# A change to a kernel

A Trainium2 kernel in Tile for eight cores. Each change is traced through the code before it is run; then its result is given, and at the end why.

## The reference

~~~python
import numpy as np
import jax
import jax.numpy as jnp
def _softmax(x, axis=-1):
    return jax.nn.softmax(x, axis=axis)
def _gelu(x):
    return jax.nn.gelu(x, approximate=True)
def _silu(x):
    return jax.nn.silu(x)
def _sigmoid(x):
    return jax.nn.sigmoid(x)
def _layernorm(x, axis=-1, eps=1e-05):
    m = jnp.mean(x, axis=axis, keepdims=True)
    v = jnp.var(x, axis=axis, keepdims=True)
    return (x - m) / jnp.sqrt(v + eps)
def _scatter_add(tgt, idx, src, axis=0):
    return tgt.at[idx].add(src)
def _segment_sum(src, seg, n):
    return jax.ops.segment_sum(src, seg, n)
kernel_name = 'mk_prb_d1_jaxref_r4_805a1b'
def setup_float32(seed: int=0):
    np.random.seed(seed)
    _w = jnp.asarray
    def _L0_attn_setup():
        import jax, jax.numpy as jnp
        import numpy as np
        E, H, W = (256, 16, 64)
        D = E // H
        def _rmsnorm(t, w):
            eps = jnp.finfo(t.dtype).eps
            return t * jax.lax.rsqrt(jnp.mean(t * t, axis=-1, keepdims=True) + eps) * w
        key = jax.random.key(0)
        ks = jax.random.split(key, 11)
        B, T = (2, 512)
        s = 1.0 / np.sqrt(E)
        return {'x': jax.random.normal(ks[0], (B, T, E), jnp.float32), 'wq': jax.random.normal(ks[1], (E, E), jnp.float32) * s, 'bq': jnp.zeros((E,), jnp.float32), 'wk': jax.random.normal(ks[2], (E, E), jnp.float32) * s, 'bk': jnp.zeros((E,), jnp.float32), 'wv': jax.random.normal(ks[3], (E, E), jnp.float32) * s, 'bv': jnp.zeros((E,), jnp.float32), 'wo': jax.random.normal(ks[4], (E, E), jnp.float32) * s, 'bo': jnp.zeros((E,), jnp.float32), 'qn_w': jnp.ones((D,), jnp.float32), 'kn_w': jnp.ones((D,), jnp.float32)}
    _L0_attn_in = _L0_attn_setup()
    def _L0_ffn_setup():
        import jax, jax.numpy as jnp
        import numpy as np
        B, T, D, FF, E, TOP_K = (8, 512, 256, 1024, 8, 2)
        key = jax.random.key(0)
        kx, kr, k1, k2 = jax.random.split(key, 4)
        x = jax.random.normal(kx, (B, T, D), dtype=jnp.float32)
        Wr = jax.random.normal(kr, (E, D), dtype=jnp.float32) * 0.02
        W1 = jax.random.normal(k1, (E, D, FF), dtype=jnp.float32) * 0.02
        W2 = jax.random.normal(k2, (E, FF, D), dtype=jnp.float32) * 0.02
        return {'x': x, 'Wr': Wr, 'W1': W1, 'W2': W2}
    _L0_ffn_in = _L0_ffn_setup()
    _d = {'L0_attn_x': _L0_attn_in['x'], 'L0_attn_wq': _L0_attn_in['wq'], 'L0_attn_bq': _L0_attn_in['bq'], 'L0_attn_wk': _L0_attn_in['wk'], 'L0_attn_bk': _L0_attn_in['bk'], 'L0_attn_wv': _L0_attn_in['wv'], 'L0_attn_bv': _L0_attn_in['bv'], 'L0_attn_wo': _L0_attn_in['wo'], 'L0_attn_bo': _L0_attn_in['bo'], 'L0_attn_qn_w': _L0_attn_in['qn_w'], 'L0_attn_kn_w': _L0_attn_in['kn_w'], 'L0_ffn_Wr': _L0_ffn_in['Wr'], 'L0_ffn_W1': _L0_ffn_in['W1'], 'L0_ffn_W2': _L0_ffn_in['W2']}
    _x0 = _d['L0_attn_x']
    _d['L0_attn_x'] = jax.random.normal(jax.random.fold_in(jax.random.key(0), 1), (8, 1024, 256), dtype=_x0.dtype)
    del _x0
    return _d
def reference_float32(L0_attn_x, L0_attn_wq, L0_attn_bq, L0_attn_wk, L0_attn_bk, L0_attn_wv, L0_attn_bv, L0_attn_wo, L0_attn_bo, L0_attn_qn_w, L0_attn_kn_w, L0_ffn_Wr, L0_ffn_W1, L0_ffn_W2):
    def _L0_attn_ref(x, wq, bq, wk, bk, wv, bv, wo, bo, qn_w, kn_w):
        import jax, jax.numpy as jnp
        import numpy as np
        E, H, W = (256, 16, 64)
        D = E // H
        def _rmsnorm(t, w):
            eps = jnp.finfo(t.dtype).eps
            return t * jax.lax.rsqrt(jnp.mean(t * t, axis=-1, keepdims=True) + eps) * w
        B, T, _ = x.shape
        q = (x @ wq + bq).reshape(B, T, H, D).transpose(0, 2, 1, 3)
        k = (x @ wk + bk).reshape(B, T, H, D).transpose(0, 2, 1, 3)
        v = (x @ wv + bv).reshape(B, T, H, D).transpose(0, 2, 1, 3)
        q = _rmsnorm(q, qn_w)
        k = _rmsnorm(k, kn_w)
        scores = jnp.einsum('bhqd,bhkd->bhqk', q, k) / jnp.sqrt(jnp.float32(D))
        row = jnp.arange(T)[:, None]
        col = jnp.arange(T)[None, :]
        invalid = (col > row) | (row - col >= W)
        neg_inf = jnp.float32(-jnp.inf)
        scores = jnp.where(invalid, neg_inf, scores)
        masked_attn = jnp.where(invalid, 0.0, jax.nn.softmax(scores, axis=-1))
        gene_means = jnp.mean(jax.nn.sigmoid(masked_attn), axis=-1)
        denom = gene_means + 0.5
        sum_inv = jnp.sum(1.0 / denom, axis=2, keepdims=True)
        fitness = 1.0 / (denom * sum_inv)
        scores = scores + jnp.log(fitness)[..., None]
        attn = jax.nn.softmax(scores, axis=-1)
        out = jnp.einsum('bhqk,bhkd->bhqd', attn, v)
        out = out.transpose(0, 2, 1, 3).reshape(B, T, E)
        return out @ wo + bo
    def _L0_ffn_ref(x, Wr, W1, W2):
        import jax, jax.numpy as jnp
        import numpy as np
        B, T, D, FF, E, TOP_K = (8, 512, 256, 1024, 8, 2)
        Bs, Ts, Ds = x.shape
        Ne = Wr.shape[0]
        xf = x.reshape(-1, Ds)
        N = xf.shape[0]
        logits = xf @ Wr.T
        topk_vals, topk_idx = jax.lax.top_k(logits, TOP_K)
        w = jax.nn.softmax(topk_vals.astype(jnp.float32), axis=-1).astype(x.dtype)
        idx_flat = topk_idx.reshape(-1)
        w_flat = w.reshape(-1)
        sort_idx = jnp.argsort(idx_flat)
        rev = sort_idx // TOP_K
        sw = w_flat[sort_idx]
        perm = xf[rev]
        S = perm.shape[0]
        chunks = perm.reshape(Ne, S // Ne, Ds)
        h = jax.nn.gelu(jnp.einsum('ecd,edf->ecf', chunks, W1), approximate=False)
        eo = jnp.einsum('ecf,efd->ecd', h, W2).reshape(S, Ds)
        out = jnp.zeros((N, Ds), dtype=x.dtype).at[rev].add(eo * sw[:, None])
        return out.reshape(Bs, Ts, Ds)
    x = L0_attn_x
    xn = _layernorm(x, axis=-1)
    x = x + _L0_attn_ref(xn, L0_attn_wq, L0_attn_bq, L0_attn_wk, L0_attn_bk, L0_attn_wv, L0_attn_bv, L0_attn_wo, L0_attn_bo, L0_attn_qn_w, L0_attn_kn_w) + _L0_ffn_ref(xn, L0_ffn_Wr, L0_ffn_W1, L0_ffn_W2)
    return x
_drawn_inputs = setup_float32
def setup_float32(seed=0):
    import zlib
    import numpy as np
    out = dict(_drawn_inputs(seed))
    spreads = {'L0_attn_bq': (0.0, 0.479),
     'L0_attn_bk': (0.0, 0.8),
     'L0_attn_bv': (0.0, 0.1),
     'L0_attn_bo': (0.0, 0.1),
     'L0_attn_qn_w': (1.0, 0.6),
     'L0_attn_kn_w': (1.0, 0.2)}
    factors = {}
    for name, (base, spread) in spreads.items():
        noise = np.random.default_rng([zlib.crc32(name.encode()), seed]).standard_normal(out[name].shape)
        drawn = base * np.exp(spread * noise) if base else spread * noise
        out[name] = jnp.asarray(drawn.astype(out[name].dtype))
    for name, factor in factors.items():
        out[name] = (out[name] * factor).astype(out[name].dtype)
    return out
def setup_inputs():
    return {k: jnp.asarray(v).astype(jnp.bfloat16) for k, v in setup_float32(0).items()}
def reference(**inputs):
    out = reference_float32(**{k: v.astype(jnp.float32) for k, v in inputs.items()})
    return jax.tree.map(lambda v: v.astype(jnp.bfloat16), out)
~~~

## The kernel

This version passes the check below. Parts that the changes do not touch are left out, as marked.

~~~python
import numpy as np
from contextlib import ExitStack
from concourse import mybir, bass
from concourse.libnrt import PhysicalAddress, get_dma_mask_from_physical, logical_to_physical_core_id
BF = mybir.dt.bfloat16
F32 = mybir.dt.float32
I32 = mybir.dt.int32
U32 = mybir.dt.uint32
ACT = mybir.ActivationFunctionType
OP = mybir.AluOpType
AX = mybir.AxisListType
NT = (5, 3)
T0 = (0, 5)
ROWS = (1280, 768)
CAP = (384, 256)
GRID = (512, 256)
SAFE = 60.0
def input_shard_spec():
    return {"L0_attn_x": (("core_a", "core_b", "hbm"), None, None)}
def _consts():
    import ml_dtypes
    p = np.arange(128)
    ident = np.eye(128)
    upper = (p[:, None] < p[None, :]).astype(float)
    ones = np.ones((128, 128))
    blkA = np.zeros((128, 32))
    blkA[p, p // 16] = 1.0
    blkT = np.zeros((128, 128))
    for j in range(4):
        for h in range(8):
# ... lines 31 to 38 stand in the diff
    par = np.stack([(p // 16) % 2 == 0, (p // 16) % 2 == 1], 1).astype(float)
    eps = np.tile(np.array([1e-5, np.finfo(np.float32).eps]), (128, 1))
    cf = np.concatenate([rev, j2048, scanm, par, eps], 1).astype(np.float32)
    cfb = np.ascontiguousarray(cf).view(ml_dtypes.bfloat16)
    rk = (np.arange(8)[None, :] < np.arange(8)[:, None]).astype(np.float32)
    rk = np.repeat(rk[:, None, :], 128, 1)
    return np.concatenate([cb[:, 0:128], cfb, cb[:, 128:]], 1), cf.shape[1], np.ascontiguousarray(rk)
def kernel(tc, ins, outs):
    nc = tc.nc
    V, A, P, T, SP = nc.vector, nc.scalar, nc.gpsimd, nc.tensor, nc.sync
    with ExitStack() as es:
        es.enter_context(tc.manual_schedule(engines={mybir.EngineType.PE, mybir.EngineType.Activation, mybir.EngineType.DVE, mybir.EngineType.SP}))
        _body(tc, ins, outs, es, nc, V, A, P, T, SP)
def _body(tc, ins, outs, es, nc, V, A, P, T, SP):
    x = ins["L0_attn_x"]
    out = outs[0]
    W1 = ins["L0_ffn_W1"]
    W2 = ins["L0_ffn_W2"]
    G = [list(range(8))]
    cbn, ncf, rkn = _consts()
    cbd = nc.inline_tensor(cbn, name="cbd")
    rkd = nc.inline_tensor(rkn, name="rkd")
    cp = es.enter_context(tc.sbuf_pool(name="c", bufs=1))
# ... lines 62 to 78 stand in the diff
    xs = cp.tile([128, 8, 256], BF, name="xs")
    xv = x[0].rearrange("(t p) d -> p t d", p=128)
    c1 = 128 + 2 * ncf
    SP.dma_start(out=xs[:, 0:4, :], in_=xv[:, 0:4, :])
    A.dma_start(out=cb[:, 0:c1], in_=cbd[:, 0:c1])
    SP.dma_start(out=xs[:, 4:8, :], in_=xv[:, 4:8, :])
    wr = cp.tile([8, 256], BF, name="wr")
    A.dma_start(out=wr[:], in_=ins["L0_ffn_Wr"][:, :])
    SP.dma_start(out=cb[:, c1:], in_=cbd[:, c1:])
    wq = cp.tile([128, 4, 2, 256], BF, name="wq")
    vec = cp.tile([6, 128], BF, name="vec")
    qk_n = cp.tile([1, 32], BF, name="qk_n")
    bo = cp.tile([1, 256], BF, name="bo")
    rk = cp.tile([128, 8], F32, name="rk")
    for i, nm in enumerate(("wq", "wk", "wv", "wo")):
        SP.dma_start(out=wq[:, i], in_=ins["L0_attn_" + nm].rearrange("(k p) f -> p k f", p=128))
    for i, nm in enumerate(("bq", "bk", "bv")):
        A.dma_start(out=vec[2 * i:2 * i + 2, :], in_=ins["L0_attn_" + nm].rearrange("(g p) -> g p", p=128))
    SP.dma_start(out=qk_n[:, 0:16], in_=ins["L0_attn_qn_w"].rearrange("(o f) -> o f", o=1))
    SP.dma_start(out=qk_n[:, 16:32], in_=ins["L0_attn_kn_w"].rearrange("(o f) -> o f", o=1))
    SP.dma_start(out=bo[:], in_=ins["L0_attn_bo"].rearrange("(o f) -> o f", o=1))
    pid = SP.partition_id()
    SP.dma_start(out=rk[:], in_=rkd[bass.ds(pid, 1), :, :].rearrange("o p r -> p (o r)"))
    w1 = cp.tile([128, 16384], BF, name="w1")
    w2 = cp.tile([128, 16384], BF, name="w2")
    def load_w1(e, eng):
        eng.dma_start(out=w1[:, e * 2048:(e + 1) * 2048].rearrange("p (k f) -> p k f", k=2), in_=W1[e].rearrange("(k p) f -> p k f", p=128))
    def load_w2(e, eng):
        eng.dma_start(out=w2[:, e * 2048:(e + 1) * 2048].rearrange("p (k f) -> p k f", k=8), in_=W2[e].rearrange("(k p) f -> p k f", p=128))
# ... lines 108 to 129 stand in the diff
    for t in range(8):
# ... lines 131 to 168 stand in the diff
    oh = [cp.tile(S3, F32, name=f"oh{k}") for k in range(2)]
    lv = cp.tile([128, 2, 8], F32, name="lv")
    rm = cp.tile([128, 8], F32, name="rm")
    M = cp.tile([128, 8, 8], BF, name="M")
    Mp = cp.tile([128, 8, 8], BF, name="Mp")
    Mt = cp.tile([128, 2, 8], BF, name="Mt")
    cnt = cp.tile([128, 2, 8], F32, name="cnt")
    loff = cp.tile([128, 2, 8], F32, name="loff")
    cum = cp.tile([128, 8, 8], F32, name="cum")
    lpos = cp.tile([128, 2, 8], F32, name="lpos")
    sidx = cp.tile([128, 2, 8], I32, name="sidx")
    tmp2 = cp.tile([128, 2, 8, 8], F32, name="tmp2")
    V.memset(Mp[:], 0.0)
    def routing():
        V.tensor_tensor(tmp[:], mv[:, :, 0:1].to_broadcast(S3), pl[:, 64:72].unsqueeze(1).to_broadcast(S3), OP.mult)
        yield
        V.tensor_tensor(L[:], pl[:, 0:64].rearrange("p (t e) -> p t e", e=8), tmp[:], OP.subtract)
        yield
        for k in range(2):
            V.tensor_reduce(lv[:, k, :], L[:], AX.X, OP.max)
            yield
            V.tensor_tensor(tmp[:], L[:], lv[:, k, :].unsqueeze(2).to_broadcast(S3), OP.is_equal)
            yield
            V.tensor_tensor(tmp[:], tmp[:], rev.unsqueeze(1).to_broadcast(S3), OP.mult)
            yield
            V.tensor_reduce(rm[:], tmp[:], AX.X, OP.max)
            yield
            V.tensor_tensor(oh[k][:], rev.unsqueeze(1).to_broadcast(S3), rm[:].unsqueeze(2).to_broadcast(S3), OP.is_equal)
            yield
            if k == 0:
                V.scalar_tensor_tensor(L[:], oh[0][:], -1e30, L[:], OP.mult, OP.add)
                yield
        V.tensor_tensor(M[:], oh[0][:], oh[1][:], OP.add)
        yield
        for j in range(5):
            for h in range(2):
                t = T0[h] + j
                if j < NT[h]:
                    dst = Mp[:, t + 1, :] if j + 1 < NT[h] else Mt[:, h, :]
                    V.tensor_tensor(dst, Mp[:, t, :], M[:, t, :], OP.add)
            yield
        T.matmul(pc[:, 64:80], lhsT=ones, rhs=Mt[:].rearrange("p h e -> p (h e)"), start=True, stop=True)
        T.matmul(pc[:, 0:64], lhsT=upper, rhs=M[:].rearrange("p t e -> p (t e)"), start=True, stop=False)
        T.matmul(pc[:, 0:64], lhsT=ones, rhs=Mp[:].rearrange("p t e -> p (t e)"), start=False, stop=True)
        V.tensor_copy(cnt[:].rearrange("p h e -> p (h e)"), pc[:, 64:80])
        yield
        V.tensor_tensor_scan(loff[:].rearrange("p h e -> p (h e)"), scanm, cnt[:].rearrange("p h e -> p (h e)"), 0.0, OP.mult, OP.add)
        yield
        V.tensor_tensor(loff[:], loff[:], cnt[:], OP.subtract)
        yield
        for h in range(2):
            a, n = T0[h], NT[h]
            V.tensor_tensor(cum[:, a:a + n, :], pc[:, 8 * a:8 * (a + n)].rearrange("p (t e) -> p t e", e=8),
                            loff[:, h, :].unsqueeze(1).to_broadcast([128, n, 8]), OP.add)
        yield
        for k in range(2):
            V.tensor_tensor(tmp2[:, k], oh[k][:], cum[:], OP.mult)
        yield
        V.tensor_reduce(lpos[:], tmp2[:], AX.X, OP.add)
# ... lines 228 to 261 stand in the diff
    one1 = cp.tile([1, 1], F32, name="one1")
    V.memset(one1[:], 1.0)
    blkw = cp.tile([128, 2], F32, name="blkw")
    bnd = cp.tile([1, 2], F32, name="bnd")
    wt = cp.tile([128, 2, 8], F32, name="wt")
# ... lines 267 to 282 stand in the diff
        lr = ap.tile([128, 512], F32, name="lr", bufs=1)
        rr = ap.tile([128, 512], BF, name="rr", bufs=2)
        A.activation(lr[:], ss[:], ACT.Ln, bias=epsl[:, 1:2], scale=1.0 / 16)
        A.activation(rr[:], lr[:], ACT.Exp, scale=-0.5)
        sss[c] = rr
    def qk_norm(c):
        rr = sss[c]
        for j in (2, 3, 0, 1):
            g = j % 2
            bc = mid()
            T.matmul(bc[:], lhsT=blkT[32 * j:32 * j + 32, :], rhs=rr[32 * j:32 * j + 32, :], start=True, stop=True)
            if j >= 2:
                V.tensor_tensor(kT[:, g, 64 + c * 512:64 + (c + 1) * 512], qb[c, j][:], bc[:], OP.mult)
                yield
            else:
# ... lines 298 to 338 stand in the diff
        V.reciprocal(ri[:], pov[:, :, 16])
        yield
        aos[t] = ap.tile([128, 16, 16], BF, name="ao")
# ... lines 342 to 351 stand in the diff
        V.tensor_tensor(wt[:, 1, :], wt[:, 1, :], rstd[:], OP.mult)
        yield
        A.activation(wt[:, 1, :], wt[:, 1, :], ACT.Exp)
        V.tensor_scalar(wt[:, 0, :], wt[:, 1, :], 1.0, None, OP.add)
        yield
        V.reciprocal(wt[:, 0, :], wt[:, 0, :])
        yield
# ... lines 359 to 369 stand in the diff
            for k in range(2):
                src = xn[:, t, :] if h == 0 else sg[:, t - 5, k, :]
                i = P.indirect_dma_start(out=xsd[h][:, :], out_offset=bass.IndirectOffsetOnAxis(ap=sidx[:, k, t:t + 1], axis=0), in_=src, in_offset=None)
                tc.declare_no_dep(i.ins, group=f"scat{h}", reason="the rows of two scatters are disjoint")
                tc.add_to_no_dep_group(f"scat{h}", i.ins)
    allc = cp.tile([128, 8, 16], F32, name="allc")
    cre = cp.tile([128, 8, 8], F32, name="cre")
    tot = cp.tile([128, 8], F32, name="tot")
    base = cp.tile([128, 2, 8], F32, name="base")
    eoff = cp.tile([128, 8], F32, name="eoff")
    BT = cp.tile([128, 2, 9, 8], F32, name="BT")
    B = cp.tile([128, 2, 9], F32, name="B")
    w = cp.tile([128, 2, 8], F32, name="w")
    wc = cp.tile([128, 2, 8], F32, name="wc")
    tab = cp.tile([128, 2, 2, 8], I32, name="tab")
    def chunks():
        V.tensor_tensor(cre[:], allc[:, :, 0:8], allc[:, :, 8:16], OP.add)
        yield
        V.tensor_reduce(tot[:], cre[:].rearrange("p r e -> p e r"), AX.X, OP.add)
        V.tensor_tensor(cre[:], cre[:], rk[:].unsqueeze(2).to_broadcast([128, 8, 8]), OP.mult)
        yield
        V.tensor_reduce(base[:, 0, :], cre[:].rearrange("p r e -> p e r"), AX.X, OP.add)
        V.tensor_tensor_scan(eoff[:], scanm[:, 0:8], tot[:], 0.0, OP.mult, OP.add)
        yield
        V.tensor_tensor(eoff[:], eoff[:], tot[:], OP.subtract)
        yield
        V.tensor_tensor(base[:, 0, :], base[:, 0, :], eoff[:], OP.add)
        yield
        V.tensor_tensor(base[:, 1, :], base[:, 0, :], cnt[:, 0, :], OP.add)
        yield
        S9 = [128, 9, 8]
        for h in range(2):
            V.tensor_tensor(BT[:, h], j2048.unsqueeze(2).to_broadcast(S9), base[:, h, :].unsqueeze(1).to_broadcast(S9), OP.subtract)
        yield
        for h in range(2):
            V.scalar_tensor_tensor(BT[:, h], BT[:, h], 0.0, cnt[:, h, :].unsqueeze(1).to_broadcast(S9), OP.max, OP.min)
        yield
        V.tensor_reduce(B[:], BT[:], AX.X, OP.add)
        yield
        V.tensor_tensor(w[:], B[:, :, 1:9], B[:, :, 0:8], OP.subtract)
        V.tensor_copy(tab[:, 0], B[:, :, 0:8])
        yield
        for h in range(2):
            V.tensor_scalar(wc[:, h], w[:, h], 1.0, float(CAP[h]), OP.max, OP.min)
        yield
        V.tensor_copy(tab[:, 1], wc[:])
    def run(*gens):
        gens = list(gens)
        while gens:
            for g_ in list(gens):
                try:
# ... lines 421 to 479 stand in the diff
    for h in range(2):
        V.memset(xgT[h][:, :, ROWS[h]:], 0.0)
        n = ROWS[h] // 128
        ld = SP.dma_start(out=xg[h][:], in_=xsd[h][:, :].rearrange("(t p) d -> p t d", p=128))
        for c in range(0, n, 4):
            m = min(4, n - c)
            ps = midb()
            for k in range(2):
                for t in range(m):
                    T.transpose(ps[:, k * 512 + t * 128:k * 512 + (t + 1) * 128], xg[h][:, c + t, k * 128:(k + 1) * 128], ident)
            V.tensor_copy(xgT[h][:, :, c * 128:(c + m) * 128], ps[:].rearrange("p (k f) -> p k f", k=2)[:, :, 0:m * 128])
    srT = [T.shape_register(i) for i in range(4)]
    srA = [A.shape_register(i) for i in range(4)]
    slots = [(h, e) for h in range(2) for e in range(8)]
    state = {}
    def slot_pre(i):
        h, e = slots[i]
        cap, grid = CAP[h], GRID[h]
        cs = V.value_load(tab[0:1, 0, h, e:e + 1], min_val=0, max_val=ROWS[h])
        wp = T.value_load(tab[0:1, 1, h, e:e + 1], min_val=1, max_val=cap)
        wa = A.value_load(tab[0:1, 1, h, e:e + 1], min_val=1, max_val=cap)
        sr, sa = srT[i % 4], srA[i % 4]
        T.move_shape([sr], [[(1, wp)]])
        A.move_shape([sa], [[(1, wa), (grid, 1024 // grid)]])
        xc = wk.tile([128, 2, cap], BF, name=f"xc{h}")
        V.tensor_copy(xc[:], xgT[h][:, :, bass.ds(cs, cap)])
        hs = wk.tile([128, 8 * grid], BF, name="hs", tag="hs", padded_shape=[128, 4096])
        state[i] = (hs, cs, sr, sa, xc)
    def slot_w1(i):
        h, e = slots[i]
        cap, grid = CAP[h], GRID[h]
        hs, cs, sr, sa, xc = state[i]
        nb = 1024 // grid
        for f0 in range(0, 8, nb):
            ph = bigs[(f0 // nb) % 2]
            for f in range(nb):
                for k in range(2):
                    o = e * 2048 + k * 1024 + (f0 + f) * 128
                    T.matmul(ph[:, f * grid:f * grid + cap].shape_from_register(sr), lhsT=w1[:, o:o + 128],
                             rhs=xc[:, k, :].shape_from_register(sr), start=(k == 0), stop=(k == 1))
            A.activation(hs[:, f0 * grid:(f0 + nb) * grid].shape_from_register(sa), ph[:].shape_from_register(sa), ACT.Gelu)
# ... lines 521 to 523 left out
    def slot_w2(i):
# ... lines 525 to 527 left out
        for dk in range(2):
            if h == 0 or dk == 0:
                py = mid()
            o_ = 0 if h == 0 else dk * 256
            for f in range(8):
                o = e * 2048 + f * 256 + dk * 128
                T.matmul(py[:, o_:o_ + cap].shape_from_register(sr), lhsT=w2[:, o:o + 128], rhs=hs[:, f * grid:f * grid + cap].shape_from_register(sr), start=(f == 0), stop=(f == 7))
                if f == 3:
                    yield
            if h == 0:
                V.tensor_copy(yT[h][:, dk, bass.ds(cs, cap)], py[:, 0:cap])
            yield
        if h == 1:
            V.tensor_copy(yT[h][:, :, bass.ds(cs, cap)], py[:].rearrange("p (k f) -> p k f", k=2))
    def y_rows(h, c, m, ys):
        ps = midb()
        for t in range(m):
            for dk in range(2):
                T.transpose(ps[:, t * 256 + dk * 128:t * 256 + dk * 128 + 128], yT[h][:, dk, (c + t) * 128:(c + t + 1) * 128], ident)
        A.copy(ys.rearrange("p t d -> p (t d)"), ps[:, 0:m * 256])
    def part0_rows():
        for c in (0, 4, 8):
            m = min(4, 10 - c)
            ys = wk.tile([128, 4, 256], BF, name="ys")
            y_rows(0, c, m, ys[:, 0:m, :])
            SP.dma_start(out=ydr[c * 128:(c + m) * 128, :].rearrange("(t p) d -> p t d", p=128), in_=ys[:, 0:m, :])
    def rank_arm(i):
        for arm in tc.SwitchCoreId([mybir.EngineType.Pool]):
            r = arm.logical % 8
            p0 = logical_to_physical_core_id(arm.logical - r, arm.node_id_4, trn_type="TRN2")
            pa = PhysicalAddress.from_phys(p0, node_id=arm.node_id_4)
            mk = get_dma_mask_from_physical(arm.pa.phys, p0)
            if r == 0:
                n = 0
                for q in range(1, 8):
                    ph_ = logical_to_physical_core_id(arm.logical + q, arm.node_id_4, trn_type="TRN2")
                    n += bin(get_dma_mask_from_physical(ph_, p0)).count("1")
                cc.wait_inc(cc.sems[i], n, acquire=[recv[i][:]])
            else:
# ... lines 567 to 577 stand in the diff
            y = wk.tile([128, 256], BF, name=f"yg{k}", bufs=5)
            P.indirect_dma_start(out=y[:], out_offset=None, in_=ydr[:, :], in_offset=bass.IndirectOffsetOnAxis(ap=sidx[:, k, t:t + 1], axis=0))
# ... lines 580 to 589 stand in the diff
        if i < 15:
            slot_pre(i + 1)
        run(*([slot_w1(i)] if i < 16 else []), *([slot_w2(i - 1)] if i > 0 else []))
        if i == 8:
            part0_rows()
            ygs = [gather_tile(t) for t in range(5)]
        if i >= 11 and i < 16:
            combine_tile(i - 11, ygs[i - 11])
            rank_arm(i - 11)
            write_out(i - 11)
    ys1 = wk.tile([128, 6, 256], BF, name="ys1", bufs=1)
    y_rows(1, 0, 4, ys1[:, 0:4, :])
# ... lines 602 to 611 stand in the diff
~~~

## The check

Each version is built for the chip and then run in the instruction-level simulator with its race detector on. The run must end, and the outputs must be finite and agree with the reference within bounds. A version can fail by a data race, a semaphore race, a deadlock, NaN or inf, wrong values, a read of memory that it has not written, or a refusal by the build. The simulator fills memory that was never written with NaN and refuses most reads of bytes that still belong to an earlier tile. Tile gives a tile its slot at its first write; tiles of one tag take their slots in the order in which the code first writes them, while other ready work may be reordered; a deadlock over slots is found when the kernel is built.

## Change 1, to the kernel above

~~~diff
--- before.py
+++ after.py
@@ -31,8 +31,11 @@
             blkT[32 * j + h, 16 * h:16 * h + 16] = 1.0
     q = np.arange(64)
     mask = np.where(p[:, None] < 64, p[:, None] > q[None, :], (p[:, None] - 64) <= q[None, :])
-    madd = np.where(np.tile(mask, (1, 8)), 0.0, -30000.0)
-    cb = np.concatenate([ident, upper, ones, blkA, blkT, madd, np.tile(mask, (1, 16)).astype(float)], 1).astype(ml_dtypes.bfloat16)
+    inval = np.where(mask, 0.0, -30000.0)
+    lA = np.tile(inval[:, 0:32].T, (4, 1))
+    lB = np.tile(inval[:, 32:64].T, (4, 1))
+    rsel = np.tile(np.eye(32), (4, 8))
+    cb = np.concatenate([ident, upper, ones, blkA, blkT, lA, lB, rsel], 1).astype(ml_dtypes.bfloat16)
     rev = np.tile(8.0 - np.arange(8), (128, 1))
     j2048 = np.tile(2048.0 * np.arange(9), (128, 1))
     scanm = np.tile((np.arange(16) % 8 != 0).astype(float), (128, 1))
@@ -62,17 +65,15 @@
     at_es = ExitStack()
     ap = at_es.enter_context(tc.sbuf_pool(name="ap", bufs=2))
     dp = es.enter_context(tc.tile_pool(name="d", bufs=1, space=bass.MemoryType.DRAM))
-    pp = es.enter_context(tc.psum_pool(name="pp", bufs=1))
-    bigs = [pp.tile([128, 1024], F32, name=f"big{i}") for i in range(2)]
-    mids = [pp.tile([128, 512], F32, name=f"mid{i}") for i in range(4)]
+    pp = at_es.enter_context(tc.psum_pool(name="pp", bufs=1))
+    mids = [pp.tile([128, 512], F32, name=f"mid{i}") for i in range(8)]
     rot = [0]
+    rng = [0, 8]
     def mid():
         rot[0] += 1
-        return mids[rot[0] % 4]
+        return mids[rng[0] + rot[0] % (rng[1] - rng[0])]
     def midb():
         return mid()[:].bitcast(BF)
-    def bank(i):
-        return bigs[i // 2][:, (i % 2) * 512:(i % 2) * 512 + 512]
     A.preload_act_table_set("natural_log_exp_and_others")
     NCB = cbn.shape[1]
     cb = cp.tile([128, NCB], BF, name="cb")
@@ -108,22 +109,22 @@
     ident = cb[:, 0:128]
     cf = cb[:, 128:c1].bitcast(F32)
     rev, j2048, scanm, par, epsl = cf[:, 0:8], cf[:, 8:17], cf[:, 17:33], cf[:, 33:35], cf[:, 35:37]
-    upper, ones, blkA, blkT, madd, mmul = cb[:, c1:c1 + 128], cb[:, c1 + 128:c1 + 256], cb[:, c1 + 256:c1 + 288], cb[:, c1 + 288:c1 + 416], cb[:, c1 + 416:c1 + 928], cb[:, c1 + 928:c1 + 1952]
+    upper, ones, blkA, blkT, lAB, rsel = cb[:, c1:c1 + 128], cb[:, c1 + 128:c1 + 256], cb[:, c1 + 256:c1 + 288], cb[:, c1 + 288:c1 + 416], cb[:, c1 + 416:c1 + 672], cb[:, c1 + 672:c1 + 928]
     zt = cp.tile([128, 512], BF, name="zt")
     V.memset(zt[:].bitcast(U32), 0)
-    for i in range(4):
+    for i in range(8):
         T.matmul(mids[i][:], lhsT=zt[:, 0:128], rhs=zt[:], start=True, stop=True)
-        T.matmul(bank(i), lhsT=zt[:, 0:128], rhs=zt[:], start=True, stop=True)
     def warm(n):
+        zb = mid()
         for i in range(n):
-            T.matmul(bank(i % 4), lhsT=zt[:, 0:128], rhs=zt[:], start=True, stop=True)
-    xnT = ap.tile([128, 2, 1088], BF, name="xnT", bufs=1)
+            T.matmul(zb[:], lhsT=zt[:, 0:128], rhs=zt[:], start=True, stop=True)
+    xnT = ap.tile([128, 2, 1024], BF, name="xnT", bufs=1)
     kT = ap.tile([128, 2, 1088], BF, name="kT", bufs=1)
-    vx = ap.tile([128, 2, 8, 16, 17], BF, name="vx", bufs=1)
-    V.memset(xnT[:, :, 0:64], 0.0)
+    va = ap.tile([128, 8, 16, 17], BF, name="va", bufs=1)
+    vs = ap.tile([128, 8, 16, 17], BF, name="vs", bufs=1)
     V.memset(kT[:, :, 0:64], 0.0)
-    V.memset(vx[:, :, :, :, 16:17], 1.0)
-    V.memset(vx[0:64, 1, 0, :, 16:17], 0.0)
+    V.memset(va[:, :, :, 16:17], 1.0)
+    V.memset(vs[0:64, 0, :, :], 0.0)
     sg = ap.tile([128, 3, 2, 640], BF, name="sg", bufs=1)
     P.memset(sg[:].rearrange("p t k f -> p (t k f)").bitcast(U32), 0)
     recv = [cp.tile([128, 8, 256], BF, name=f"recv{t}") for t in range(8)]
@@ -131,38 +132,51 @@
         P.memset(recv[t][:].rearrange("p r f -> p (r f)").bitcast(U32), 0)
     st = cp.tile([128, 8, 6], F32, name="st")
     mv = cp.tile([128, 8, 2], F32, name="mv")
-    xT = ap.tile([128, 2, 1024], BF, name="xT", tag="xT", bufs=1)
+    xT = ap.tile([128, 2, 1024], BF, name="xT", tag="pe", bufs=2)
     wrT = cp.tile([128, 2, 8], BF, name="wrT")
-    ps = midb()
-    for k in range(2):
-        T.transpose(ps[:, k * 8:k * 8 + 8], wr[:, k * 128:(k + 1) * 128], ident[0:8, 0:8])
-    pst = []
-    for c in range(2):
-        pst.append(midb())
-        for k in range(2):
-            for t in range(4):
-                T.transpose(pst[c][:, k * 512 + t * 128:k * 512 + (t + 1) * 128], xs[:, 4 * c + t, k * 128:(k + 1) * 128], ident)
-        A.copy(xT[:, :, c * 512:(c + 1) * 512], pst[c][:, :].rearrange("p (k f) -> p k f", k=2))
-    V.bn_stats(out=st[:, 0, :], in_=xs[:, 0, :])
-    V.tensor_copy(wrT[:].rearrange("p k e -> p (k e)"), ps[:, 0:16])
-    for t in range(1, 8):
-        V.bn_stats(out=st[:, t, :], in_=xs[:, t, :])
-        V.bn_aggr(out=mv[:, t - 1, :], in_=st[:, t - 1, :])
-    V.bn_aggr(out=mv[:, 7, :], in_=st[:, 7, :])
     rstd = cp.tile([128, 8], F32, name="rstd")
-    nmr = cp.tile([128, 8], F32, name="nmr")
-    A.activation(rstd[:], mv[:, :, 1], ACT.Ln, bias=epsl[:, 0:1])
-    A.activation(rstd[:], rstd[:], ACT.Exp, scale=-0.5)
     xn = ap.tile([128, 5, 256], BF, name="xn", bufs=1)
     def xrow(t):
         return xn[:, t, :] if t < 5 else sg[:, t - 5, 0, 0:256]
+    def transposes(c, row):
+        ps = midb()
+        for k in range(2):
+            for t in range(4):
+                T.transpose(ps[:, k * 512 + t * 128:k * 512 + (t + 1) * 128], row(4 * c + t)[:, k * 128:(k + 1) * 128], ident)
+        return ps[:, :].rearrange("p (k f) -> p k f", k=2)
+    def stats_pair(t):
+        V.bn_stats(out=st[:, t, :], in_=xs[:, t, :])
+        V.bn_stats(out=st[:, t + 1, :], in_=xs[:, t + 1, :])
+        V.bn_aggr(out=mv[:, t, :], in_=st[:, t, :])
+        V.bn_aggr(out=mv[:, t + 1, :], in_=st[:, t + 1, :])
+    def root(c):
+        A.activation(rstd[:, 4 * c:4 * c + 4], mv[:, 4 * c:4 * c + 4, 1], ACT.Ln, bias=epsl[:, 0:1])
+        A.activation(rstd[:, 4 * c:4 * c + 4], rstd[:, 4 * c:4 * c + 4], ACT.Exp, scale=-0.5)
+    def normed(t):
+        V.tensor_scalar(xrow(t), xs[:, t, :], mv[:, t, 0:1], rstd[:, t:t + 1], OP.subtract, OP.mult)
+    pw = midb()
+    for k in range(2):
+        T.transpose(pw[:, k * 8:k * 8 + 8], wr[:, k * 128:(k + 1) * 128], ident[0:8, 0:8])
+    pst = [transposes(c, lambda t: xs[:, t, :]) for c in range(2)]
+    stats_pair(0)
+    stats_pair(2)
+    root(0)
+    A.copy(xT[:, :, 0:512], pst[0])
+    A.copy(xT[:, :, 512:1024], pst[1])
+    V.tensor_copy(wrT[:].rearrange("p k e -> p (k e)"), pw[:, 0:16])
+    stats_pair(4)
+    for t in range(4):
+        normed(t)
+    pn = transposes(0, xrow)
+    stats_pair(6)
+    root(1)
+    V.tensor_copy(xnT[:, :, 0:512], pn)
     pl = mid()
     for t in range(8):
         for k in range(2):
             T.matmul(pl[:, t * 8:t * 8 + 8], lhsT=xT[:, k, t * 128:(t + 1) * 128], rhs=wrT[:, k, :], start=(k == 0), stop=(k == 1))
     for k in range(2):
         T.matmul(pl[:, 64:72], lhsT=ones, rhs=wrT[:, k, :], start=(k == 0), stop=(k == 1))
-    warm(8)
     S3 = [128, 8, 8]
     L = cp.tile(S3, F32, name="L")
     tmp = cp.tile(S3, F32, name="tmp")
@@ -228,34 +242,22 @@
         yield
         V.tensor_copy(sidx[:], lpos[:])
     def side_work():
-        V.scalar_tensor_tensor(nmr[:], mv[:, :, 0], -1.0, rstd[:], OP.mult, OP.mult)
-        yield
-        for t in (0, 2, 4, 6):
-            V.tensor_scalar(xrow(t), xs[:, t, :], mv[:, t, 0:1], rstd[:, t:t + 1], OP.subtract, OP.mult)
-            A.activation(xrow(t + 1), xs[:, t + 1, :], ACT.Identity, bias=nmr[:, t + 1:t + 2], scale=rstd[:, t + 1:t + 2])
-            yield
+        for t in range(4, 8):
+            normed(t)
+            yield
+        pn = transposes(1, xrow)
         V.scalar_tensor_tensor(prod[:], qk_n[:, 0:16].unsqueeze(1).to_broadcast([1, 8, 16]), 0.25, qk_n[:, 16:32].unsqueeze(1).to_broadcast([1, 8, 16]), OP.mult, OP.mult)
         yield
+        V.tensor_copy(xnT[:, :, 512:1024], pn)
+        yield
+        ps = mid()
+        T.matmul(ps[:, 0:1], lhsT=prod[:].rearrange("o a b -> o (a b)"), rhs=one1[:], start=True, stop=True)
         V.tensor_reduce(bnd[:, 0:1], prod[:].rearrange("o a b -> o (a b)"), AX.X, OP.max, apply_absolute_value=True)
         yield
+        V.tensor_scalar(blkw[:], par, ps[:, 0:1], None, OP.mult)
+        yield
         V.tensor_scalar(bnd[:, 1:2], bnd[:, 0:1], SAFE / 16.0, None, OP.is_le)
         yield
-        for c in range(2):
-            ps = midb()
-            for k in range(2):
-                for t in range(4):
-                    T.transpose(ps[:, k * 512 + t * 128:k * 512 + (t + 1) * 128], xrow(4 * c + t)[:, k * 128:(k + 1) * 128], ident)
-            A.copy(xnT[:, :, 64 + c * 512:64 + (c + 1) * 512], ps[:, :].rearrange("p (k f) -> p k f", k=2))
-            if c == 0:
-                ps = midb()
-                T.transpose(ps[:, 0:6], vec[:], ident[0:6, 0:6])
-                V.tensor_copy(vb[:], ps[:, 0:4])
-                V.tensor_copy(bvT[:], ps[:, 4:6])
-                yield
-                ps = mid()
-                T.matmul(ps[:, 0:1], lhsT=prod[:].rearrange("o a b -> o (a b)"), rhs=one1[:], start=True, stop=True)
-                V.tensor_scalar(blkw[:], par, ps[:, 0:1], None, OP.mult)
-                yield
     vb = cp.tile([128, 4], F32, name="vb")
     bvT = cp.tile([128, 2], BF, name="bvT")
     prod = cp.tile([1, 8, 16], F32, name="prod")
@@ -267,16 +269,17 @@
     qx = ap.tile([128, 2, 2, 1024], BF, name="qx", bufs=1)
     qb = {}
     sss = {}
-    def qk_mm(c):
-        for j in range(4):
+    def qk_mm(c, hi=4, lo=0):
+        for j in range(lo, hi):
+            ps = mid()
             for k in range(2):
-                T.matmul(bank(j), lhsT=wq[:, j // 2, k, (j % 2) * 128:(j % 2) * 128 + 128], rhs=xnT[:, k, 64 + c * 512:64 + (c + 1) * 512], start=(k == 0), stop=(k == 1))
+                T.matmul(ps[:], lhsT=wq[:, j // 2, k, (j % 2) * 128:(j % 2) * 128 + 128], rhs=xnT[:, k, c * 512:(c + 1) * 512], start=(k == 0), stop=(k == 1))
             qb[c, j] = ap.tile([128, 512], BF, name="qb", bufs=8)
-            A.activation(qb[c, j][:], bank(j), ACT.Identity, bias=vb[:, j:j + 1])
+            A.activation(qb[c, j][:], ps[:], ACT.Identity, bias=vb[:, j:j + 1])
     def qk_sq(c):
         ss = mid()
         for j in range(4):
-            sq = ap.tile([128, 512], BF, name="sq", bufs=3)
+            sq = ap.tile([128, 512], BF, name="sq", bufs=2)
             V.tensor_tensor(sq[:], qb[c, j][:], qb[c, j][:], OP.mult)
             T.matmul(ss[32 * j:32 * j + 32, :], lhsT=blkA, rhs=sq[:], start=True, stop=True)
             yield
@@ -298,41 +301,47 @@
                 for e in range(2):
                     V.scalar_tensor_tensor(qx[:, g, e, c * 512:(c + 1) * 512], bc[:], blkw[:, e:e + 1], qb[c, j][:], OP.mult, OP.mult)
                     yield
-    def v_proj(t2, s):
+    def v_proj(t2):
         ps = mid()
         for u in range(2):
-            c0 = (2 * t2 + u) * 128 + (0 if s else 64)
+            c0 = (2 * t2 + u) * 128
             for k in range(2):
                 T.matmul(ps[:, u * 256:(u + 1) * 256], lhsT=xnT[:, k, c0:c0 + 128], rhs=wq[:, 2, k, :], start=(k == 0), stop=(k == 1))
-        A.copy(vx[:, s, 2 * t2:2 * t2 + 2, :, 0:16].rearrange("p t h d -> p (t h) d"), ps[:].rearrange("p (th d) -> p th d", d=16))
+        A.copy(va[:, 2 * t2:2 * t2 + 2, :, 0:16].rearrange("p t h d -> p (t h) d"), ps[:].rearrange("p (th d) -> p th d", d=16))
+    def v_shift(c):
+        lo = max(4 * c, 1)
+        SP.dma_start(out=vs[64:128, 4 * c:4 * c + 4, :, :], in_=va[0:64, 4 * c:4 * c + 4, :, :])
+        SP.dma_start(out=vs[0:64, lo:4 * c + 4, :, :], in_=va[64:128, lo - 1:4 * c + 3, :, :])
     at = cp.tile([128, 2, 1024], BF, name="at")
     pes, pos, aos = {}, {}, {}
     def scores(t, half):
         rs = (2 * half, 2 * half + 1)
-        if half == 0:
+        for m in range(2):
             for r in rs:
-                T.matmul(bank(r), lhsT=ident, rhs=madd, start=True, stop=False)
+                T.matmul(mids[r][:].rearrange("p (c q) -> p c q", q=64)[:, :, m * 32:m * 32 + 32], lhsT=lAB[32 * r:32 * r + 32, m * 128:m * 128 + 128], rhs=rsel[32 * r:32 * r + 32, :],
+                         start=True, stop=False, skip_group_check=True)
         for u in range(2):
             b = 2 * t + u
             for g in range(2):
                 for r in rs:
-                    T.matmul(bank(r)[:, u * 256 + g * 128:u * 256 + g * 128 + 128], lhsT=kT[32 * r:32 * r + 32, g, 64 * b:64 * b + 128],
-                             rhs=qx[32 * r:32 * r + 32, g, :, 64 * b:64 * b + 64], start=(half == 1), stop=(half == 1 or (u == 1 and g == 1)))
+                    T.matmul(mids[r][:, u * 256 + g * 128:u * 256 + g * 128 + 128],
+                             lhsT=kT[32 * r:32 * r + 32, g, 64 * b:64 * b + 128],
+                             rhs=qx[32 * r:32 * r + 32, g, :, 64 * b:64 * b + 64],
+                             start=False, stop=(u == 1 and g == 1), skip_group_check=True)
         if half == 0:
-            pes[t] = ap.tile([128, 2048], BF, name="pe", bufs=2)
-        A.activation(pes[t][:, half * 1024:(half + 1) * 1024], bigs[half][:], ACT.Exp)
-        if half == 1:
-            V.tensor_tensor(pes[t][:, 1024:2048], pes[t][:, 1024:2048], mmul, OP.mult)
+            pes[t] = ap.tile([128, 2048], BF, name="pe", tag="pe", bufs=2)
+        for r in rs:
+            A.activation(pes[t][:, r * 512:(r + 1) * 512], mids[r][:], ACT.Exp)
     def av(t, half):
         if half == 0:
             pos[t] = mid()
+        pv = pes[t][:].rearrange("p (r u g e q) -> p r u g e q", r=4, u=2, g=2, e=2)
         for r in (2 * half, 2 * half + 1):
             for g in range(2):
                 for e in range(2):
                     hd = g * 8 + 2 * r + e
                     for u in range(2):
-                        c0 = r * 512 + u * 256 + g * 128 + e * 64
-                        T.matmul(pos[t][u * 64:u * 64 + 64, hd * 17:hd * 17 + 17], lhsT=pes[t][:, c0:c0 + 64], rhs=vx[:, 1 - u, t, hd, :], start=True, stop=True)
+                        T.matmul(pos[t][u * 64:u * 64 + 64, hd * 17:hd * 17 + 17], lhsT=pv[:, r, u, g, e, :], rhs=(va if u else vs)[:, t, hd, :], start=True, stop=True)
     def at_norm(t):
         pov = pos[t][:, 0:272].rearrange("p (h d) -> p h d", d=17)
         ri = ap.tile([128, 16], F32, name="ri")
@@ -342,10 +351,17 @@
         V.tensor_tensor(aos[t][:], pov[:, :, 0:16], ri[:].unsqueeze(2).to_broadcast([128, 16, 16]), OP.mult)
         yield
     def at_tr(t):
-        ps = midb()
+        ps = mid()[:].bitcast(BF)
         for k in range(2):
             T.transpose(ps[:, k * 128:(k + 1) * 128], aos[t][:].rearrange("p h d -> p (h d)")[:, k * 128:(k + 1) * 128], ident)
         V.tensor_copy(at[:, :, t * 128:(t + 1) * 128], ps[:, 0:256].rearrange("p (k f) -> p k f", k=2))
+    xres = cp.tile([128, 8, 256], F32, name="xres")
+    def wo_tile(t):
+        ps = mid()
+        for k in range(2):
+            T.matmul(ps[:, 0:256], lhsT=at[:, k, t * 128:(t + 1) * 128], rhs=wq[:, 3, k, :], start=(k == 0), stop=False)
+        T.matmul(ps[:, 0:256], lhsT=ones[0:1, :], rhs=bo2[:], start=False, stop=True)
+        V.tensor_tensor(xres[:, t, :], ps[:, 0:256], xs[:, t, :], OP.add)
     def gates():
         V.tensor_tensor(wt[:, 1, :], lv[:, 1, :], lv[:, 0, :], OP.subtract)
         yield
@@ -359,11 +375,9 @@
         V.tensor_tensor(wt[:, 1, :], wt[:, 1, :], wt[:, 0, :], OP.mult)
         yield
         for t in range(3):
-            V.tensor_copy(sg[:, t, 1, 0:256], sg[:, t, 0, 0:256])
-            yield
+            P.tensor_copy(sg[:, t, 1, 0:256], sg[:, t, 0, 0:256])
             for k in range(2):
-                V.tensor_scalar(sg[:, t, k, 256 + 128 * t:384 + 128 * t], ident, wt[:, k, 5 + t:6 + t], None, OP.mult)
-            yield
+                P.tensor_scalar(sg[:, t, k, 256 + 128 * t:384 + 128 * t], ident, wt[:, k, 5 + t:6 + t], None, OP.mult)
     xsd = [dp.tile([1280, 256], BF, name="xsd0"), dp.tile([768, 640], BF, name="xsd1")]
     def scatter(h):
         for t in range(T0[h], T0[h] + NT[h]):
@@ -421,59 +435,85 @@
                     next(g_)
                 except StopIteration:
                     gens.remove(g_)
+    pvv = midb()
+    T.transpose(pvv[:, 0:6], vec[:], ident[0:6, 0:6])
+    V.tensor_copy(vb[:], pvv[:, 0:4])
+    V.tensor_copy(bvT[:], pvv[:, 4:6])
+    qk_mm(0)
+    rg, sd = routing(), side_work()
+    for _ in range(13):
+        next(rg)
+        next(sd, None)
+    for _ in sd:
+        pass
+    v_proj(0)
+    v_proj(1)
+    qk_mm(1, 2)
     pc = mid()
-    run(routing(), side_work())
+    run(rg, qk_sq(0))
     cc = es.enter_context(tc.collective(replica_groups=G, shared_outs=[r[:] for r in recv] + [allc[:]], sems=9))
     inc = cc.remote_dma_broadcast_einops(allc[:], cnt[:].rearrange("p h e -> p (h e)"), remote_sem=cc.sems[8], repeat="R p f -> S p R f")
     scatter(0)
     cc.wait_inc(cc.sems[8], inc, acquire=[allc[:]])
     load_w1(0, SP)
     load_w2(0, SP)
-    qk_mm(0)
-    for t2 in range(2):
-        for s_ in range(2):
-            v_proj(t2, s_)
-    run(qk_sq(0), gates())
+    v_shift(0)
+    qk_mm(1, 4, 2)
+    load_w1(1, A)
+    run(gates(), qk_norm(0))
     scatter(1)
-    load_w1(1, A)
-    qk_mm(1)
     load_w2(1, A)
-    run(qk_norm(0), qk_sq(1))
-    for t2 in range(2, 4):
-        for s_ in range(2):
-            v_proj(t2, s_)
-    load_w1(2, A)
-    run(qk_norm(1))
-    load_w2(2, A)
+    bo2 = cp.tile([1, 256], BF, name="bo2")
     ps = mid()
     for k in range(2):
         T.matmul(ps[0:1, 0:256], lhsT=bvT[:, k:k + 1], rhs=wq[:, 3, k, :], start=(k == 0), stop=(k == 1))
-    bo2 = cp.tile([1, 256], BF, name="bo2")
     V.tensor_tensor(bo2[:], ps[0:1, 0:256], bo[:], OP.add)
-    ch = chunks()
-    wl = [(f, e) for e in range(3, 8) for f in (load_w1, load_w2)]
-    for t in range(10):
+    rng[0] = 4
+    v_proj(2)
+    v_proj(3)
+    v_shift(1)
+    def second():
+        for _ in qk_sq(1):
+            yield
+        yield
+        for _ in qk_norm(1):
+            yield
+        for _ in chunks():
+            yield
+    se = second()
+    wl = [(f, e) for e in range(2, 8) for f in (load_w1, load_w2)]
+    for t in range(11):
         if t < 8:
             scores(t, 0)
         if 1 <= t <= 8:
             av(t - 1, 0)
+        for _ in range(2):
+            if wl and t < 7:
+                f_, e_ = wl.pop(0)
+                f_(e_, A)
         if t < 8:
             scores(t, 1)
-            for _ in range(2):
-                if wl and t < 6:
-                    f_, e_ = wl.pop(0)
-                    f_(e_, A)
-        if t >= 2:
-            at_tr(t - 2)
         if 1 <= t <= 8:
             av(t - 1, 1)
             for _ in at_norm(t - 1):
-                next(ch, None)
-    for _ in ch:
+                next(se, None)
+        for _ in range(5 if t < 3 else 2):
+            next(se, None)
+        if 2 <= t <= 9:
+            at_tr(t - 2)
+        if t >= 3:
+            wo_tile(t - 3)
+    for _ in se:
         pass
     ydr = dp.tile([ROWS[0], 256], BF, name="ydr")
     at_es.close()
     wk = es.enter_context(tc.sbuf_pool(name="wk", bufs=2, reuse_waits="tile"))
+    pq = es.enter_context(tc.psum_pool(name="pq", bufs=1, reuse_waits="tile"))
+    bigs = [pq.tile([128, 1024], F32, name=f"big{i}") for i in range(2)]
+    mids = [pq.tile([128, 512], F32, name=f"md{i}") for i in range(4)]
+    rng[:] = [0, 4]
+    for z in mids:
+        T.matmul(z[:], lhsT=zt[:, 0:128], rhs=zt[:], start=True, stop=True)
     xgT = [cp.tile([128, 2, ROWS[h] + CAP[h]], BF, name=f"xgT{h}") for h in range(2)]
     yT = [wk.tile([128, 2, ROWS[h] + CAP[h]], BF, name=f"yT{h}", bufs=1) for h in range(2)]
     xg = [cp.tile([128, 10, 256], BF, name="xg0"), cp.tile([128, 6, 640], BF, name="xg1")]
@@ -567,11 +607,6 @@
                 cc.remote_dma(recv[i][:, r, :], recv[i][:, 0, :], remote_sem=cc.sems[i], pid=pa.pnc, routing_id=pa.rid, dma_engine_mask=mk)
     def write_out(t):
         SP.dma_start(out=out[:, t * 128:(t + 1) * 128, :].rearrange("r p d -> p r d"), in_=recv[t][:])
-    def resid(t, ps, first_stop):
-        T.matmul(ps, lhsT=ident, rhs=xs[:, t, :], start=True, stop=False)
-        for k in range(2):
-            T.matmul(ps, lhsT=at[:, k, t * 128:(t + 1) * 128], rhs=wq[:, 3, k, :], start=False, stop=False)
-        T.matmul(ps, lhsT=ones[0:1, :], rhs=bo2[:], start=False, stop=first_stop)
     def gather_tile(t):
         yg = []
         for k in range(2):
@@ -580,10 +615,8 @@
             yg.append(y)
         return yg
     def combine_tile(t, yg):
-        ps = mid()
-        resid(t, ps[:, 0:256], True)
         acc = wk.tile([128, 256], F32, name="acc")
-        V.scalar_tensor_tensor(acc[:], yg[0][:], wt[:, 0, t:t + 1], ps[:, 0:256], OP.mult, OP.add)
+        V.scalar_tensor_tensor(acc[:], yg[0][:], wt[:, 0, t:t + 1], xres[:, t, :], OP.mult, OP.add)
         V.scalar_tensor_tensor(recv[t][:, 0, :], yg[1][:], wt[:, 1, t:t + 1], acc[:], OP.mult, OP.add)
     slot_pre(0)
     for i in range(17):
@@ -602,10 +635,9 @@
     y_rows(1, 4, 2, ys1[:, 4:6, :])
     for t in range(3):
         ps = mid()
-        resid(5 + t, ps[:, 0:256], False)
         for c in range(6):
-            T.matmul(ps[:, 0:256], lhsT=xg[1][:, c, 256 + 128 * t:384 + 128 * t], rhs=ys1[:, c, :], start=False, stop=(c == 5))
-        A.copy(recv[5 + t][:, 0, :], ps[:, 0:256])
+            T.matmul(ps[:, 0:256], lhsT=xg[1][:, c, 256 + 128 * t:384 + 128 * t], rhs=ys1[:, c, :], start=(c == 0), stop=(c == 5))
+        V.tensor_tensor(recv[5 + t][:, 0, :], ps[:, 0:256], xres[:, 5 + t, :], OP.add)
     for t in range(3):
         rank_arm(5 + t)
         write_out(5 + t)
~~~

### Trace

1. The diff, in order.
- Constants: `madd` and `mmul` become `lA`, `lB` (128x128 each) and `rsel` (128x256).
- PSUM: `pp` holds eight one-bank `mids`, the pool belongs to `at_es`, and `rng` bounds the rotation.
- `warm` uses one bank; `vx` becomes `va` and `vs`; `xnT` loses its 64-column pad; `xT` shares tag `pe`.
- Normalisation is reordered in halves (`stats_pair`, `root`, `normed`); `side_work` is rewritten.
- `qk_mm` takes a range of j and rotating banks; `sq` has 2 buffers.
- `v_proj` makes one copy; `v_shift` fills `vs` by DMA.
- `scores` masks all four banks by matmul; `av` re-indexes.
- `wo_tile` and `xres` replace `resid`; `gates` puts the `sg` work on Pool.
- The main order changes; pool `pq` opens after `at_es.close()`; `combine_tile` and the last loop add `xres`.

2. Constant columns. After c1 come upper 128, ones 128, blkA 32, blkT 128, reaching c1+416. `lAB` takes 416:672 and `rsel` 672:928, which equals 128+128+256. Row group r of `lAB[..., m*128:...]` is `inval[:, 32m:32m+32].T`, K=32 by M=128. `rsel` repeats the 32-identity eight times, so the product puts inval[p, 32m+q'] in column c*64+32m+q'. Bank columns run u*256+g*128+e*64+q, so c in 0..7 matches. The layout is right.

3. Does the rotation overwrite a held bank? Calls: pw 1, pst 2 and 3, pn 4, pl 5, pvv 6, `qk_mm(0)` 7,0,1,2, side work 3 and 4, `v_proj` 5 and 6, `qk_mm(1, 2)` 7 and 0, pc 1. `v_proj(0)` reuses pl's bank 5, but routing reads pl only in its first two steps, issued inside the 13 `next(rg)` trips. Then ss takes 2 while pc keeps 1 until routing ends. Next come `qk_mm(1, 4, 2)` in 3 and 4, `qk_norm(0)` in 5,6,7,0, and the bo2 bank is 1. No holder is displaced early.

4. With `rng[0] = 4`, call 26 lands on 6 and 27 on 7. At t=0 five `next(se)` calls take ss (call 28, bank 4) through four yields and its activations. At t=1 pos[0] is call 29, bank 5; two steps of `qk_norm(1)` use 6 and 7 while pos is normalised, then 4, then 5 after pos's last read has been issued. `scores` uses mids 0 to 3 only. kT for c=1 is first needed at t=4 (columns 512:640) and is produced at t=1. Closed.

5. Values. Block u=0 of tile t needs keys from 64 before the tile: `vs[0:64, t]` from `va[64:128, t-1]` and `vs[64:128, t]` from `va[0:64, t]`. `v_shift(0)` has lo=1, reading tiles 0..3, written by `v_proj(0)` and `v_proj(1)`; `v_shift(1)` reads tiles 3..7, after `v_proj(3)`. `vs[0:64, 0]` is zeroed, including column 16, and the ones column of `va` travels with the DMA. Every byte has a writer.

6. Row tiles in `scores`: the Trainium skill's PSUM page says different row tiles may not access one bank at the same time. Each r has its own bank `mids[r]`, and both mask and score matmuls of that bank use rows 32r. No collision.

7. Do the masks survive accumulation? The lines are `for m in range(2):` / `for r in rs:` / `T.matmul(mids[r]...[:, :, m * 32:m * 32 + 32], ..., start=True, stop=False, skip_group_check=True)`, followed by score matmuls with `start=False`. Take r=0, t=0.
- m=0: start clears the bits of bank mids[0] in all four quadrants, writes columns c*64+0..31 with 0 or -30000, and sets those bits.
- m=1: start again. The PSUM page says a matmul with `first_mm` clears the bits, not the data, over the whole 2 KiB bank on the quadrants written, whichever columns it writes. Columns c*64+0..31 keep their data with bits clear; columns c*64+32..63 are written and set.
- Score matmul u=0, g=0 writes columns 0:128 with `start=False`. Columns 0..31 and 64..95 have clear bits, so they are overwritten with the raw score. Columns 32..63 and 96..127 have set bits, so the score is added to the mask.

Both m instructions are on TensorE, whose matmuls start and complete in program order, so the sequence is fixed.

8. Could anything restore the lost half? The old `V.tensor_tensor(... mmul ...)` on half 1 is removed, and `A.activation(pes[t][:, r * 512:(r + 1) * 512], mids[r][:], ACT.Exp)` is the only processing before `av`. `skip_group_check=True` stands on these matmuls, and the skill says the chip raises no error for this case. A middle trip, t=4, half=1, r=2 and 3, gives the same result, as does t=7. So queries with q mod 64 below 32 see all 128 keys of the window, every head and tile.

9. Size and finiteness. For q=0, 63 earlier in-window keys plus itself should be weighted; keys at p=0 and p=65..127, 64 of 128, are now admitted, including future ones. Both numerator and the ones-column denominator change, so the output is a different average. Raw scores through Exp were already taken unmasked on half 1 before the change, so magnitudes stay finite. The pad keys of tile 0 give exp(0)=1 times zero rows of `vs`, and the denominator remains positive.

10. Remaining places. `pq` asks 2x2+4 = 8 banks after the old pool closes. The new mids get a zero matmul before `py[:, 0:cap]` is copied whole; Gelu reads `ph` through `sa`, just the columns the matmuls wrote. `xT` and `pe` are both 4096 bytes per partition, and the second pe waits for xT's readers. `wo_tile(t-3)` runs for 0..7, one trip after `at_tr` of that tile, and `bo2` is written earlier. Pool's `sg` operations touch SBUF only. Nothing earlier is found.

11. Forecast: the second start in each bank certainly discards the first half of the additive mask on every schedule, and the run should reach the output comparison with finite values. Wrong values are the expected failure; the residual doubt is whether the deviation exceeds the unseen bounds, which half of all attention rows make likely.

Verdict before the run: it gives wrong values (chance of passing: 5 in 100).

### Result

The version gave wrong values.

~~~text
AssertionError: relative error 1.128892e-01 > 2e-2
assert 0.11288922457812824 < 0.02
~~~

## Trying a fix

Step 7 found this fault: the m=1 mask matmul's `start=True` clears the bits that m=0 set, so `start=False` scores overwrite half the mask. That explains relative error 1.128892e-01 against 2e-2. Only m=0 may start the bank; m=1 then overwrites its still-clear columns and sets them.

~~~diff
--- before.py
+++ after.py
@@ -320,5 +320,5 @@
             for r in rs:
                 T.matmul(mids[r][:].rearrange("p (c q) -> p c q", q=64)[:, :, m * 32:m * 32 + 32], lhsT=lAB[32 * r:32 * r + 32, m * 128:m * 128 + 128], rhs=rsel[32 * r:32 * r + 32, :],
-                         start=True, stop=False, skip_group_check=True)
+                         start=(m == 0), stop=False, skip_group_check=True)
         for u in range(2):
             b = 2 * t + u
~~~

Each bank is cleared once by m=0, over all four quadrants. With m=1 the other 256 columns are clear, so they are overwritten with mask values; all 512 bits are then set and every score adds to its mask. Banks, tiles and space totals do not change. The remaining risk is a second value error hidden under the 0.11 deviation; the mask layout, shifted values and other start flags were recounted and hold. Chance of passing: 93 in 100.

The patched version passed the check.

The run confirms the cure: with one `start=True` per bank in each `scores` call, both mask halves survive and the outputs agree with the reference; the patched version was not run on a chip. The patch adds no wait and gives up no part of the change. It keeps `skip_group_check=True` on masks and scores, an argument that no run tested alone. The second value error that the forecast allowed for did not appear.

## Why change 1 failed

The Trainium skill's PSUM page gives the rule: a matmul that starts a group clears the written-bits, not the data, of the whole 2 KiB bank on the quadrants it writes. Before the change, half 0 had one `madd` start covering all 512 columns of a bank, and half 1 was masked by `mmul` after `Exp`.

The page measures this rule on trn2, and TensorE matmuls run in program order, so a chip would give wrong numbers too, with no error raised (not run).

The trace in hindsight. The forecast was right, and by the real cause: step 7 decided it, and step 8 rightly found no later masking. Step 9's count holds: for q=0 the mask admits p=1..63 and p=64, so 63+1=64 valid, and p=0 with p=65..127 gives 1+63=64 invalid. Step 4's five `next(se)` calls at t=0 match `5 if t < 3`, besides the two made at the yields of `at_norm`, which start at t=1.

The doubt in step 11, whether the deviation exceeds the bounds, is settled by the message. Steps 3 and 4 counted the `mid()` calls, those inside the generators included; the patched version keeps that rotation, and it passed.

To carry over. When a change writes one PSUM bank with several matmuls on disjoint columns and later adds onto them, count the `start=True` matmuls per bank and quadrant that come before the last add: a second one makes the next add onto the first one's columns overwrite them.
